# A change to a kernel

A Trainium2 kernel in raw Bass. Each change is traced through the code before it is run; then its result is given, and at the end why.

## The inputs

From the reference program:

~~~python
kernel_name = 'mk_hybrid_d1_jaxref_r8_26ca5f'
~~~

The reference program's inputs, by name, type and shape:

~~~text
L0_attn_a_x: float32 [16, 256, 128]
L0_attn_a_log_A_real: float32 [128, 64]
L0_attn_a_A_imag: float32 [128, 64]
L0_attn_a_C_re: float32 [128, 64]
L0_attn_a_C_im: float32 [128, 64]
L0_attn_a_log_dt: float32 [128]
L0_attn_a_D: float32 [128]
L0_attn_a_ln_w: float32 [128]
L0_attn_a_ln_b: float32 [128]
L0_attn_b_Wqkv: float32 [128, 384]
L0_attn_b_Wout: float32 [128, 128]
L0_ffn_gate_w: float32 [128, 8]
L0_ffn_gate_b: float32 [8]
L0_ffn_w1: float32 [8, 128, 512]
L0_ffn_b1: float32 [8, 512]
L0_ffn_w2: float32 [8, 512, 128]
L0_ffn_b2: float32 [8, 128]
L0_ffn_ws1: float32 [128, 512]
L0_ffn_bs1: float32 [512]
L0_ffn_ws2: float32 [512, 128]
L0_ffn_bs2: float32 [128]
~~~

## The kernel

This version passes the check below. Parts that the changes do not touch are left out, as marked.

~~~python
from contextlib import ExitStack
import numpy as np
import concourse.bass as bass
from concourse import mybir
ALU = mybir.AluOpType
ACT = mybir.ActivationFunctionType
AX = mybir.AxisListType
F32 = mybir.dt.float32
F16 = mybir.dt.float16
BF16 = mybir.dt.bfloat16
I32 = mybir.dt.int32
P = 128
D = 128
NB, SEQ = 16, 256
NT = NB * SEQ // P
TPB = SEQ // P
BANK = 512
EPS = 1e-5
NM = 64
LF = 16
NFFT = 2 * SEQ
NFT = NFFT // P
CB = BANK // D
NCG = NB // CB
ROUND = 12582912.0
TWO_PI_HI = 6.28125
TWO_PI_LO = 2 * np.pi - TWO_PI_HI
TURN = 6.283185
NE, HID = 8, 512
NX = NE + 1
MT = HID // P
GT = BANK // P
NG = NT // GT
WS = 1024.0
UN = 8
TS = 2 * P
SLOTS = 2 * NT * P // TS + NE
ROW = 2 * D + 2
NH, HD = 16, 8
GH, HG = 4, 4
WQ = 64.0
LOGIT = WQ * WQ * HD ** 0.5
LOWEST = -3.0e38
ARENA = 22 * 1024 + 512
class Bag:
    pass
def norm_statistics(dve, link, stats, m):
    me, mo = stats[:, :, 1], stats[:, :, 4]
    se, so = stats[:, :, 2], stats[:, :, 5]
    dve.tensor_tensor(m.a, me, mo, ALU.add)
    dve.tensor_tensor(m.d, me, mo, ALU.subtract)
    link(dve.tensor_tensor(m.s, se, so, ALU.add))
    dve.tensor_scalar(m.mean, m.a, 0.5, None, ALU.mult)
    dve.tensor_tensor(m.q, m.d, m.d, ALU.mult)
    link(dve.tensor_scalar(m.s, m.s, 1.0 / D, EPS, ALU.mult, ALU.add))
    return dve.scalar_tensor_tensor(m.vareps, m.q, 0.25, m.s, ALU.mult, ALU.add)
def rows_of(buffer, first, last):
    m = Bag()
    m.a, m.d, m.s, m.q, m.mean, m.vareps, m.rstd, m.nmr = (buffer[:, i, first:last] for i in range(8))
    return m
def stage_semaphores(nc, ctx, prefix):
    taken = []
    def sem(name):
        taken.append(nc.alloc_semaphore(name=prefix + name))
        return taken[-1]
    def clear():
        nc.clear_and_free_semaphores(taken)
        nc.all_engine_barrier()
    ctx.callback(clear)
    return sem
def weight_jobs(t):
    jobs = []
    for e in range(NX):
        jobs.append((t.dram["w1"][e], t.W1H[:, e, :], t.W1L[:, e, :], HID, WS))
        jobs.append((t.dram["w2"][e].rearrange("(m p) d -> p m d", p=P), t.W2H[:, e], t.W2L[:, e], HID, WS))
    jobs.append((t.dram["gate_w"], t.GWH, t.GWL, NE, WS))
    for k in range(2):
        s = slice(HG * k, HG * k + HG)
        jobs.append((t.dram["w_qk"][:, s, :], t.QKWH[:, s, :], t.QKWL[:, s, :], HG * P, WQ))
    jobs.append((t.dram["w_vo"], t.VOWH, t.VOWL, 2 * D, WQ))
    return jobs
def conv_stage(nc, t):
    with ExitStack() as ctx:
# ... lines 84 to 86 left out
        def carve(*shape):
            n = int(np.prod(shape))
            v = scratch[:, at[0]:at[0] + n]
            at[0] += n
            if len(shape) == 2:
                v = v.rearrange("p (a b) -> p a b", b=shape[1])
            if len(shape) == 3:
                v = v.rearrange("p (a b c) -> p a b c", b=shape[1], c=shape[2])
            return v
        FW = carve(TPB, NFFT)
        IV = carve(NFT, SEQ)
        PRM = carve(6, D)
        WLN = carve(2, D)
        OFF = carve(4)
        DCOL = carve(1)
        KEEP = carve(2)
        TMP = carve(24, D)
# ... lines 104 to 106 left out
        KCH = carve(SEQ)
        KLAG = carve(TPB, D)
        SPK = carve(4, 2, D)
        WHOLEB = t.XN[:, 0:LF, :]
        KDIG = PHR
        M4 = [v.rearrange("p a h -> p (a h)").rearrange("p (k n) -> p k n", n=BANK) for v in (KQ, PHR)]
        YS = scratch[:, mag_at:mag_at + 2 * NFT * BANK].rearrange("p (k n) -> p k n", n=BANK)
        RN = SINB.rearrange("p a h -> p (a h)").rearrange("p (k n) -> p k n", n=BANK)
        XN = t.XN
        ps = t.psum
# ... lines 117 to 131 left out
        NS = len(t.STG)
# ... lines 133 to 135 left out
        def staged(i):
            v = t.STG[i % NS][:, 0:jobs[i][3]]
            return v.rearrange("p (m d) -> p m d", d=D) if len(jobs[i][1].shape) == 3 else v
        EARLY = NS
# ... lines 140 to 142 left out
        C_RE, C_IM, LAR, AIM, LDT, DT = 2, 3, 0, 1, 4, 5
# ... lines 144 to 150 left out
            def load(i):
                if i >= NS:
                    sp.wait_ge(low, i - NS + 1)
                sp.dma_start(staged(i), jobs[i][0]).then_inc(job_in[i % NS], 16)
# ... lines 155 to 169 left out
            def link(ins):
                link.n += 1
                ins.then_inc(pool_step, 1)
                pool.wait_ge(pool_step, link.n)
# ... lines 174 to 198 left out
            def sums(g, k):
                pool.wait_ge(prod_ready, 2 * g + k + 1)
                if g >= 2:
                    pool.wait_ge(inv_mm, 2 * (g - 1))
                ys = YS[:, NFT * (g % 2) + k, :]
                yi = YS[:, NFT * (g % 2) + 2 + k, :]
                nc.gpsimd.tensor_tensor(ys, M4[k][:, 0, :], M4[k][:, 1, :], ALU.subtract)
                nc.gpsimd.tensor_tensor(yi, M4[k][:, 2, :], M4[k][:, 3, :], ALU.add).then_inc(ys_ready, 1)
            def root(g):
                s = slice(8 * g, 8 * g + 8)
                pool.wait_ge(r_var, g + 1)
                nc.gpsimd.tensor_tensor(m.rstd[:, s], m.vareps[:, s], t.MHALF[:, 0:8], ALU.pow).then_inc(r_rstd, 1)
            def finish(g):
                for tt in range(TPB if g < NCG - 1 else 1):
                    pool.wait_ge(scaled, 2 * g + tt + 1)
                    rn = RN[:, 2 * (g % 2) + tt, :].rearrange("p (b h) -> p b h", h=D)
                    res = t.RES[:, 2 * CB * g + tt:2 * CB * (g + 1):2, :]
                    link(nc.gpsimd.tensor_tensor(rn, rn, WLN[:, 1:2, :].broadcast_to([P, CB, D]), ALU.add))
                    nc.gpsimd.tensor_tensor(res, res, rn, ALU.add).then_inc(res_ready, 1)
# ... lines 218 to 254 left out
            def split_high(portion):
                for i in portion:
                    act.wait_ge(job_in[i % NS], 16 * (i // NS + 1))
                    nc.scalar.activation(jobs[i][1], staged(i), ACT.Copy, scale=jobs[i][4]).then_inc(high, 1)
# ... lines 259 to 264 left out
            def normalise(g):
                act.wait_ge(x_nmr, g + 1)
                for i in range(TPB * CB * g, TPB * CB * (g + 1)):
                    ins = nc.scalar.activation(XN[:, i, :], t.RES[:, i, :], ACT.Identity,
                                               bias=m.nmr[:, i:i + 1], scale=m.rstd[:, i:i + 1])
                ins.then_inc(xn_ready, 1)
# ... lines 271 to 296 left out
            def forward(g, k):
                n = 2 * g + k
                if n >= 2:
                    pe.wait_ge(prod_ready, n - 1)
                for i, ft in enumerate((k, 2 + k)):
                    for st in range(TPB):
                        ins = pe.matmul(ps[2 * (n % 2) + i], FW[:, st, P * ft:P * ft + P],
                                        XN[:, 2 * CB * g + st:2 * CB * (g + 1):2, :], start=(st == 0), stop=(st == TPB - 1))
                ins.then_inc(fwd_mm, 1)
            def inverse(g):
                pe.wait_ge(ys_ready, 2 * g + 2)
                for tt in range(TPB):
                    if g >= 2:
                        pe.wait_ge(rn_ready, 2 * (g - 2) + tt + 1)
                    for ft in range(NFT):
                        ins = pe.matmul(ps[6 - 2 * (g % 2) + tt], IV[:, ft, P * tt:P * tt + P], YS[:, NFT * (g % 2) + ft, :],
                                        start=(ft == 0), stop=(ft == NFT - 1))
                    ins.then_inc(inv_mm, 1)
# ... lines 315 to 348 left out
        def _(dve):
            def link(ins):
                link.n += 1
                ins.then_inc(dve_step, 1)
                dve.wait_ge(dve_step, link.n)
            link.n = 0
            tt_, ts, stt = dve.tensor_tensor, dve.tensor_scalar, dve.scalar_tensor_tensor
            def turn_rest(phase, whole):
                link(ts(whole, phase, ROUND, -ROUND, ALU.add, ALU.add))
                return tt_(phase, phase, whole, ALU.subtract)
            EA, DTC = PRM[:, LAR, :], PRM[:, DT, :]
            AR, R1, R16, E1R, SN = (TMP[:, i, :] for i in (0, 1, 2, 3, 4))
            CS = TMP[:, 5, :]
# ... lines 362 to 384 left out
            CRE, CIM, AIMC = PRM[:, C_RE, :], PRM[:, C_IM, :], PRM[:, AIM, :]
            dve.wait_ge(mags, 1)
            dve.wait_ge(sines, 2)
            EXD = MAG2[:, 1, :]
# ... lines 389 to 416 left out
            def x_statistics(g):
                tiles = slice(TPB * CB * g, TPB * CB * (g + 1))
                for i in range(tiles.start, tiles.stop):
                    ins = dve.bn_stats(t.STATS[:, i, :], t.RES[:, i, :])
                link(ins)
                norm_statistics(dve, link, t.STATS[:, tiles, :], rows_of(t.NRM, tiles.start, tiles.stop)).then_inc(x_var, 1)
            def x_offsets(g):
                m = rows_of(t.NRM, TPB * CB * g, TPB * CB * (g + 1))
                dve.wait_ge(x_rstd, g + 1)
                stt(m.nmr, m.mean, -1.0, m.rstd, ALU.mult, ALU.mult).then_inc(x_nmr, 1)
            def split_low(portion):
                for i in portion:
                    dve.wait_ge(high, i + 1)
                    stt(jobs[i][2], staged(i), jobs[i][4], jobs[i][1], ALU.mult, ALU.subtract).then_inc(low, 1)
# ... lines 431 to 449 left out
            FA, FB, FD = SPK[:, 0], SPK[:, 1], SPK[:, 2]
# ... lines 451 to 456 left out
            def wide(f):
                return f.rearrange("p (o h) -> p o h", o=1).broadcast_to([P, CB, D])
            def products(g, k):
                n = 2 * g + k
                dve.wait_ge(fwd_mm, n + 1)
                if n >= 2:
                    dve.wait_ge(ys_ready, n - 1)
                re = ps[2 * (n % 2)].rearrange("p (b h) -> p b h", h=D)
                im = ps[2 * (n % 2) + 1].rearrange("p (b h) -> p b h", h=D)
                out = M4[k].rearrange("p k (b h) -> p k b h", h=D)
                tt_(out[:, 0], re, wide(FA[:, k, :]), ALU.mult)
                tt_(out[:, 1], im, wide(FB[:, k, :]), ALU.mult)
                tt_(out[:, 2], re, wide(FB[:, k, :]), ALU.mult)
                tt_(out[:, 3], im, wide(FD[:, k, :]), ALU.mult).then_inc(prod_ready, 1)
            def statistics(g):
                for tt in range(TPB):
                    dve.wait_ge(inv_mm, 2 * g + tt + 1)
                    for b in range(CB):
                        ins = dve.bn_stats(t.STATS[:, 4 * tt + b, :], ps[6 - 2 * (g % 2) + tt][:, D * b:D * b + D])
                link(ins)
                mg = rows_of(t.NRM, NT + 8 * g, NT + 8 * g + 8)
                norm_statistics(dve, link, t.STATS[:, 0:8, :], mg).then_inc(r_var, 1)
                dve.wait_ge(r_rstd, g + 1)
                stt(mg.nmr, mg.mean, -1.0, mg.rstd, ALU.mult, ALU.mult).then_inc(r_nmr, 1)
            def scale(g):
                for tt in range(TPB):
                    dve.wait_ge(rn_ready, 2 * g + tt + 1)
                    rn = RN[:, 2 * (g % 2) + tt, :].rearrange("p (b h) -> p b h", h=D)
                    tt_(rn, rn, WLN[:, 0:1, :].broadcast_to([P, CB, D]), ALU.mult).then_inc(scaled, 1)
            def residual_statistics(g):
                dve.wait_ge(res_ready, 2 * g + 2 if g < NCG - 1 else 2 * g + 1)
                for i in range(TPB * CB * g, TPB * CB * (g + 1)):
                    dve.bn_stats(t.RSTATS[:, i, :], t.RES[:, i, :])
# ... lines 490 to 510 left out
CHUNK = 2 * GT
# ... lines 512 to 515 left out
    part = Bag()
    part.low = low
    def tiles(c):
        return slice(CHUNK * c, CHUNK * c + CHUNK)
    def gpsimd(pool):
        pool.wait_ge(var, 1)
        for c in range(NT // CHUNK):
            s = tiles(c)
            nc.gpsimd.tensor_tensor(m.rstd[:, s], m.vareps[:, s], t.MHALF[:, s], ALU.pow).then_inc(rstd, 1)
    def tensor(pe):
        for g in range(NG):
            c = g // 2
            pe.wait_ge(xn[c % 2], 2 * (c // 2) + g % 2 + 1)
            if g >= 4:
                pe.wait_ge(low, g - 3)
            for j in range(GT):
                ins = pe.transpose(t.psum[g % 4][:, P * j:P * j + P], t.XN[:, GT * g + j, :], t.ID)
            ins.then_inc(turned, 1)
# ... lines 534 to 547 left out
        def link(ins):
            link.n += 1
            ins.then_inc(dve_step, 1)
            dve.wait_ge(dve_step, link.n)
# ... lines 552 to 567 left out
    part.gpsimd, part.tensor, part.scalar, part.vector = gpsimd, tensor, scalar, vector
    return part
def shared_stage(nc, t, tag):
    with ExitStack() as ctx:
# ... lines 572 to 577 left out
        sent, second = [sem(f"sent{i}") for i in range(2)], sem("second")
        HF = t.arena[:, 0:2 * MT * BANK].rearrange("p (s m n) -> p s m n", m=MT, n=BANK)
        H16 = t.arena[:, 2 * MT * BANK:4 * MT * BANK].bitcast(F16).rearrange("p (s k m n) -> p s k m n", s=2, k=2, m=MT)
        e = NE
        BIAS = t.B1[:, e, :]
        ROWI = t.ROWS.bitcast(I32)
# ... lines 584 to 586 left out
        INC, POS, TEMP = (at[:, i * n:(i + 1) * n].rearrange("p (e t) -> p e t", t=NT) for i in range(5, 8))
        ONE = at[:, 8 * n:9 * n]
        CHOSEN = at[:, 9 * n:9 * n + n // 2].bitcast(F16).rearrange("p (e t) -> p e t", t=NT)
        S = at[:, 10 * n:10 * n + 8 * NT].rearrange("p (k t) -> p k t", t=NT)
        M1, M2, MV, GAP, DEN, PK = (S[:, i, :] for i in range(6))
        E8 = at[:, 11 * n:11 * n + 8 * NE].rearrange("p (k e) -> p k e", e=NE)
        LASTS, COUNT, TILES, UPTO, SHIFT = (E8[:, i, :] for i in range(5))
        CMP = at[0:1, 12 * n:12 * n + SLOTS * NE].rearrange("p (s e) -> p s e", e=NE)
        EIDF = at[0:1, 12 * n + SLOTS * NE:12 * n + SLOTS * (NE + 1)]
        block = ctx.enter_context(nc.Block())
        def wide(v):
            return v.rearrange("p (t o) -> p t o", o=1).broadcast_to([P, NT, NE])
        HALVES = [slice(NT // 2 * h, NT // 2 * (h + 1)) for h in range(2)]
        @block.gpsimd
        def _(pool):
# ... lines 602 to 609 left out
            for k in range(2):
                pool.wait_ge(placed, k + 1)
                for h, s in enumerate(HALVES):
                    if k == 1:
                        pool.wait_ge(sent[h], 16 * NT // 2)
                        nc.gpsimd.iota(ROWI[:, s, ROW // 2 - 1], pattern=[[P, NT // 2]], base=NT * P + NT // 2 * P * h,
                                       channel_multiplier=1).then_inc(second, 1)
                        pool.wait_ge(second, h + 1)
                    for i in range(NT // 2 * h, NT // 2 * (h + 1)):
                        nc.gpsimd.indirect_dma_start(xs, bass.IndirectOffsetOnAxis(ap=t.PLACE[:, k, i:i + 1], axis=0),
# ... lines 620 to 623 left out
        def _(pe):
# ... lines 625 to 634 left out
            def up(g):
                for m in range(MT):
                    pe.wait_ge(hidden, MT * g + m + 1)
                    ms, xs = slice(P * m, P * m + P), slice(BANK * g, BANK * (g + 1))
                    pe.matmul(t.psum[m], t.W1H[:, e, ms], t.XTH[:, xs], start=True, stop=False)
                    pe.matmul(t.psum[m], t.W1H[:, e, ms], t.XTL[:, xs], start=False, stop=False)
                    pe.matmul(t.psum[m], t.W1L[:, e, ms], t.XTH[:, xs], start=False, stop=True).then_inc(up_mm, 1)
            def down(g):
                pe.wait_ge(split, g + 3)
                pe.wait_ge(merged, g + 1)
                for j in range(GT):
                    out = t.psum[4 + g % 2][:, D * j:D * j + D]
                    pe.matmul(out, t.ONES16[0:2, :], t.B2P[0:2, e, :], start=True, stop=False)
                    for m in range(MT):
                        js = slice(P * j, P * j + P)
                        hh, hl = H16[:, g % 2, 0, m, js], H16[:, g % 2, 1, m, js]
                        pe.matmul(out, hh, t.W2H[:, e, m, :], start=False, stop=False)
                        pe.matmul(out, hh, t.W2L[:, e, m, :], start=False, stop=False)
# ... lines 653 to 678 left out
            def link(ins):
                link.n += 1
                ins.then_inc(dve_step, 1)
                dve.wait_ge(dve_step, link.n)
# ... lines 683 to 685 left out
            def first_of_largest(out, logits, largest):
                link(dve.tensor_reduce(largest, logits, AX.X, ALU.max))
                link(tt(EQ, logits, wide(largest), ALU.is_equal))
                link(tt(V, EQ, rank, ALU.mult))
                link(dve.tensor_reduce(MV, V, AX.X, ALU.max))
                link(tt(out, V, wide(MV), ALU.is_equal))
# ... lines 692 to 741 left out
            def split_step(g):
                dve.wait_ge(down_mm, g + 1)
                dve.wait_ge(hidden, MT * g + 2 * MT)
                dve.tensor_copy(H16[:, g % 2, 0], HF[:, g % 2]).then_inc(high, 1)
                dve.wait_ge(high, g + 1)
                dve.tensor_tensor(H16[:, g % 2, 1], HF[:, g % 2], H16[:, g % 2, 0], ALU.subtract).then_inc(split, 1)
            def merge_step(g):
                dve.wait_ge(down_mm, g + 3)
                res = t.RES[:, GT * g:GT * g + GT, :]
                stt(res, t.psum[4 + g % 2].rearrange("p (j d) -> p j d", d=D), 1.0 / WS, res, ALU.mult, ALU.add).then_inc(merged, 1)
# ... lines 752 to 756 left out
def routed_stage(nc, t, tag, store=None):
    with ExitStack() as ctx:
        sem = stage_semaphores(nc, ctx, f"s{tag}_")
        at = [0]
        def carve(dt, *shape):
            n = int(np.prod(shape))
            words = n if dt == F32 else n // 2
            v = t.arena[:, at[0]:at[0] + words]
            at[0] += words
            v = v if dt == F32 else v.bitcast(dt)
            names = "abcde"[:len(shape)]
            if len(shape) > 1:
                v = v.rearrange(f"p ({' '.join(names)}) -> p {' '.join(names)}", **dict(zip(names, shape)))
            return v
        NHALF = TS // P
        CT = 8
        SLOT = [carve(F16, NHALF, ROW) for _ in range(UN)]
        XST = [carve(F16, 2, TS) for _ in range(2)]
        HF = [carve(F32, MT, TS) for _ in range(2)]
        H16 = [carve(F16, 2, MT, TS) for _ in range(4)]
        Y = [carve(F32, NHALF, D) for _ in range(4)]
        BIAS = [carve(F32, MT) for _ in range(4)]
        BACK = [carve(F32, 2, CT, D) for _ in range(2)]
# ... lines 780 to 785 left out
        ps = t.psum
        UP = [t.psum_all[:, 2 + 2 * i:4 + 2 * i, :].rearrange("p b (m n) -> p (b m) n", n=TS) for i in range(2)]
        bias_set, second_weighted = sem("bias_set"), sem("second_weighted")
        block = ctx.enter_context(nc.Block())
        def after(eng, s, n):
            if not (isinstance(n, int) and n <= 0):
                eng.wait_ge(s, n)
        def rounds(eng, body):
            body(0, True, False)
            with eng.Fori(1, SLOTS // UN - 1) as k:
                body(k, False, False)
            body(SLOTS // UN - 1, False, True)
        def written(k, i):
            return k * (16 * NHALF * UN // 4) + 16 * NHALF * (i // 4 + 1)
        names = [0]
        def expert_values(eng, k, table):
            names[0] += 1
            regs = [eng.alloc_register(f"{tag}_experts{names[0]}_{i}") for i in range(UN)]
            eng.load(regs, t.EID[0:1, table, k, :])
            return [eng.snap(r, min_val=0, max_val=NE - 1) for r in regs]
        @block.sync
        def _(sp):
            tiles = xs.rearrange("(s h p) r -> s p h r", p=P, h=NHALF)
            def body(k, first, last):
                for i in range(UN):
                    after(sp, y_out[i % 4], written(k, i) - 16 * NHALF * (UN // 4))
                    sp.dma_start(SLOT[i].bitcast(I32), tiles[k * UN + i]).then_inc(slot_in[i], 16)
# ... lines 813 to 816 left out
            def fetch(c):
                for k in range(2):
                    sp.dma_start(BACK[c % 2][:, k], rows[:, k, CT * c:CT * c + CT]).then_inc(back_in[c % 2], 16)
# ... lines 820 to 831 left out
        def _(pool):
            def body(k, first, last):
                for i in range(UN):
                    after(pool, gated, k * UN + i)
                    after(pool, y_set, k * UN + i + 1)
                    nc.gpsimd.tensor_tensor(t.GATE[:, 0:1], t.MHALF[:, 0:1], t.MHALF[:, 0:1], ALU.add).then_inc(gated, 1)
                    for h in range(NHALF):
                        target = SLOT[i].bitcast(I32)[:, h, ROW // 2 - 1:ROW // 2]
                        nc.gpsimd.indirect_dma_start(yo, bass.IndirectOffsetOnAxis(ap=target, axis=0), Y[i % 4][:, h], None,
                                                     bounds_check=2 * NT * P - 1, oob_is_err=False).then_inc(y_out[i % 4], 16)
            rounds(pool, body)
        @block.tensor
        def _(pe):
            def turn(k, i):
                n = k * UN + i
                after(pe, slot_in[i], 16 * k + 16)
                after(pe, xt_set, n - 1)
                for part in range(2):
                    for h in range(NHALF):
                        at = TS * part + P * h
                        ins = pe.transpose(ps[i % 2].bitcast(F16)[:, at:at + P],
                                           SLOT[i][:, h, P * part:P * part + P], t.ID16)
                ins.then_inc(turned, 1)
            def up(k, i, e):
                n = k * UN + i
                after(pe, xt_set, n + 1)
                after(pe, hidden, n - 1)
                for m in range(MT):
                    out, ms = UP[i % 2][:, m, :], slice(P * m, P * m + P)
                    pe.matmul(out, t.W1H[:, e, ms], XST[i % 2][:, 0], start=True, stop=False)
                    pe.matmul(out, t.W1H[:, e, ms], XST[i % 2][:, 1], start=False, stop=False)
                    ins = pe.matmul(out, t.W1L[:, e, ms], XST[i % 2][:, 0], start=False, stop=True)
                ins.then_inc(up_mm, 1)
            def down(k, i, e):
# ... lines 866 to 868 left out
                for h in range(NHALF):
                    out = ps[6 + i % 2][:, D * h:D * h + D]
                    pe.matmul(out, t.ONES16[0:2, :], t.B2P[0:2, e, :], start=True, stop=False)
                    for m in range(MT):
                        hh, hl = (H16[i % 4][:, part, m, P * h:P * h + P] for part in range(2))
                        pe.matmul(out, hh, t.W2L[:, e, m, :], start=False, stop=False)
                        pe.matmul(out, hh, t.W2H[:, e, m, :], start=False, stop=False)
                        ins = pe.matmul(out, hl, t.W2H[:, e, m, :], start=False, stop=(m == MT - 1))
                ins.then_inc(down_mm, 1)
            def body(k, first, last):
                mine = expert_values(pe, k, 0)
                late = expert_values(pe, k, 1)
                if first:
                    turn(0, 0)
                for i in range(UN):
                    if not (last and i == UN - 1):
                        turn(k if i < UN - 1 else k + 1, (i + 1) % UN)
                    up(k, i, mine[i])
                    if not (first and i < 2):
                        down(k, i - 2, late[i])
                if last:
                    down(k, UN - 2, mine[UN - 2])
                    down(k, UN - 1, mine[UN - 1])
            rounds(pe, body)
        @block.scalar
        def _(act):
            def take(k, i):
                n = k * UN + i
                after(act, turned, n + 1)
                after(act, up_mm, n - 1)
                nc.scalar.activation(XST[i % 2], ps[i % 2].bitcast(F16)[:, 0:2 * TS].rearrange("p (k n) -> p k n", n=TS),
                                     ACT.Copy).then_inc(xt_set, 1)
            def body(k, first, last):
                if first:
                    take(0, 0)
                for i in range(UN):
                    n = k * UN + i
                    if not (last and i == UN - 1):
                        take(k if i < UN - 1 else k + 1, (i + 1) % UN)
                    after(act, bias_set, n + 1)
                    after(act, split, n - 1)
                    after(act, up_mm, n + 1)
                    for m in range(MT):
                        ins = nc.scalar.activation(HF[i % 2][:, m], UP[i % 2][:, m], ACT.Gelu,
                                                   bias=BIAS[i % 4][:, m:m + 1], scale=1.0 / WS)
                    ins.then_inc(hidden, 1)
# ... lines 915 to 923 left out
        def _(dve):
            def take_out(k, i):
                n = k * UN + i
                after(dve, down_mm, n + 1)
                after(dve, y_out[i % 4], written(k, i) - 16 * NHALF)
                dve.tensor_copy(Y[i % 4], ps[6 + i % 2][:, 0:NHALF * D].rearrange("p (h d) -> p h d", d=D)).then_inc(y_set, 1)
            def fetch_bias(i, e):
                dve.tensor_copy(BIAS[i % 4], t.B1[:, e, :]).then_inc(bias_set, 1)
            def body(k, first, last):
                ahead = expert_values(dve, k, 2)
                if first:
                    for i, e in enumerate(expert_values(dve, 0, 0)[0:2]):
                        fetch_bias(i, e)
                for i in range(UN):
                    n = k * UN + i
                    after(dve, hidden, n + 1)
                    after(dve, down_mm, n - 3)
                    dve.tensor_copy(H16[i % 4][:, 0], HF[i % 2]).then_inc(high, 1)
                    dve.wait_ge(high, n + 1)
                    dve.tensor_tensor(H16[i % 4][:, 1], HF[i % 2], H16[i % 4][:, 0], ALU.subtract).then_inc(split, 1)
                    if not (last and i >= UN - 2):
                        fetch_bias(i + 2, ahead[i])
                    if not (first and i < 2):
                        take_out(k, i - 2)
                if last:
                    take_out(k, UN - 2)
                    take_out(k, UN - 1)
# ... lines 951 to 966 left out
def attention_stage(nc, t):
    with ExitStack() as ctx:
# ... lines 969 to 971 left out
        def carve(dt, *shape):
            n = int(np.prod(shape))
            words = n if dt == F32 else n // 2
            v = t.arena[:, at[0]:at[0] + words]
            at[0] += words
            v = v if dt == F32 else v.bitcast(dt)
            names = "abcde"[:len(shape)]
            if len(shape) > 1:
                v = v.rearrange(f"p ({' '.join(names)}) -> p {' '.join(names)}", **dict(zip(names, shape)))
            return v
        QPAD = [carve(F16, HG, GH, SEQ) for _ in range(2)]
        KST = [carve(F16, HG, SEQ) for _ in range(2)]
        QST = carve(F16, HG, SEQ)
        HI = carve(F16, 2, SEQ)
        V32 = [carve(F32, TPB, NH, 32) for _ in range(2)]
        PR = [carve(F32, 3, BANK) for _ in range(2)]
        OT = [carve(F32, HG, SEQ) for _ in range(2)]
        ATT = carve(F32, TPB, D)
        ATH, ATL = carve(F16, SEQ), carve(F16, SEQ)
        MX = carve(F32, 2, TPB, GH, 2)
        M16 = carve(F16, 2, TPB, GH, 2, 2)
        MROW = [carve(F16, SEQ) for _ in range(2)]
        RC = carve(F32, TPB, NH)
        IDB, MASKB, MASKT = carve(BF16, P), carve(BF16, GH, P), carve(BF16, GH, P)
        ID16 = t.ID16
        CWF, CRF = carve(F32, 2 * HG, P), carve(F32, SEQ)
        CW, CR = carve(F16, 2 * HG, P), carve(F16, SEQ)
        LOWROW = t.LOW
        XH = t.XTH.rearrange("p (b n) -> p b n", n=SEQ)
        XL = t.XTL.rearrange("p (b n) -> p b n", n=SEQ)
        RESB = t.RES.rearrange("p (b t) d -> p b (t d)", t=TPB)
        ps = t.psum
        (consts_in, cleared, masks, cast, ready, m_high, rc_set) = (sem(n) for n in (
            "consts_in", "cleared", "masks", "cast", "ready", "m_high", "rc_set"))
        (proj, v_mm, hi, parts, vset, m_mm, m_red, m16, mt_mm, mrow_set) = (sem(n) for n in (
            "proj", "v_mm", "hi", "parts", "vset", "m_mm", "m_red", "m16", "mt_mm", "mrow_set"))
        qpad_in, mrow_in = [sem(f"qpad_in{h}") for h in range(2)], [sem(f"mrow_in{h}") for h in range(2)]
        (st_mm, exps, av_mm, ot_set, ft_mm, att, fa_mm, att_hi, att_lo, fo_mm, added) = (sem(n) for n in (
            "st_mm", "exps", "av_mm", "ot_set", "ft_mm", "att", "fa_mm", "att_hi", "att_lo", "fo_mm", "added"))
        block = ctx.enter_context(nc.Block())
        def after(eng, s, n):
            if not (isinstance(n, int) and n <= 0):
                eng.wait_ge(s, n)
        def steps(body):
            def peeled(b):
                body(b, b % 2, (0 <= b < NB, -1 <= b < NB - 1, b < NB - 2, 1 <= b, 2 <= b))
            return peeled, lambda b, q: body(b, q, (True, True, True, True, True))
        def pipeline(eng, body):
            peeled, full = steps(body)
            for b in range(-2, 2):
                peeled(b)
            with eng.Fori(0, (NB - 4) // 2) as k:
                for i in range(2):
                    full(2 * k + (2 + i), i)
            for b in range(NB - 2, NB + 1):
                peeled(b)
        @block.sync
        def _(sp):
            sp.dma_start(CWF[0:3], t.dram["cw"]).then_inc(consts_in, 16)
            sp.dma_start(CRF[0:3], t.dram["cr"]).then_inc(consts_in, 16)
            sp.wait_ge(ready, 1)
            def spread_q(c, r, h):
                after(sp, parts, 8 * c + 4 * h + 4)
                for g in range(GH):
                    q = slice(32 * g, 32 * g + 32)
                    sp.dma_start(QPAD[r][q, 2 * h:2 * h + 2, g, :], QST[q, 2 * h:2 * h + 2, :]).then_inc(qpad_in[h], 16)
            def spread_m(c, r, h):
                after(sp, mrow_set, 2 * c + h + 1)
                for g in range(GH):
                    for part in range(2):
                        row, src = 32 * g + 26 + part, 4 * g + 2 * part
                        sp.dma_start(QPAD[r][row:row + 1, 2 * h:2 * h + 2, g, :],
                                     MROW[h][src:src + 2, :]).then_inc(mrow_in[h], 16)
            def body(b, q, stages):
                second, first, projections, output, finished = stages
                if second:
                    spread_m(b, q, 1)
                if projections:
                    spread_q(b + 2, q, 0)
                if first:
                    spread_m(b + 1, 1 - q, 0)
                if projections:
                    spread_q(b + 2, q, 1)
            pipeline(sp, body)
        @block.gpsimd
        def _(pool):
            norm.gpsimd(pool)
            words = [v.rearrange("p G g n -> p (G g n)").bitcast(F32) for v in QPAD]
            for v in (words[0], words[1], V32[0], V32[1], IDB, MASKB, MASKT):
                nc.gpsimd.memset(v, 0.0).then_inc(cleared, 1)
            pool.wait_ge(cleared, 7)
            for v in V32:
                nc.gpsimd.memset(v[:, :, :, 8:9], 1.0).then_inc(masks, 1)
            nc.gpsimd.affine_select(out=IDB, in_=IDB, compare_op=ALU.not_equal, fill=1.0, base=0,
# ... lines 1066 to 1071 left out
        def _(pe):
            def project(c, G):
                for k in range(2):
                    out = ps[0][:, SEQ * k:SEQ * k + SEQ]
                    for i, (w, x) in enumerate(((t.QKWH, XH), (t.QKWH, XL), (t.QKWL, XH))):
                        pe.matmul(out, w[:, HG * k + G, :], x[:, c, :], start=(i == 0), stop=False)
                    ins = pe.matmul(out, CW[0:3, HG * k + G, :], CR[0:3, :], start=False, stop=True)
                ins.then_inc(proj, 1)
            def values(c):
                for tile in range(TPB):
                    js = slice(P * tile, P * tile + P)
                    for i, (x, w) in enumerate(((XH, t.VOWH), (XL, t.VOWH), (XH, t.VOWL))):
                        ins = pe.matmul(ps[0][:, js], x[:, c, js], w[:, 0:D], start=(i == 0), stop=(i == 2))
                ins.then_inc(v_mm, 1)
            def maxima(c, r, G, blocks):
                if G % 2 == 0 and 0 in blocks:
                    after(pe, qpad_in[G // 2], 64 * c + 64)
                for k in blocks:
                    n = 3 * G + k
                    bank = ps[2 + n % 2]
                    after(pe, m_red, 12 * c + n - 1)
                    if k == 0:
                        pe.matmul(bank, IDB, MASKB.rearrange("p g n -> p (g n)"), start=True, stop=False)
                        for g in range(GH):
                            ins = pe.matmul(bank[:, P * g:P * g + P], QPAD[r][:, G, g, 0:P], KST[r][:, G, 0:P],
                                            start=False, stop=(g == GH - 1))
                    else:
                        out = bank.rearrange("p (h t n) -> p h t n", t=TPB, n=P)
                        pe.matmul(out[:, :, 1, :], IDB, MASKB[:, 0:2, :], start=True, stop=False, skip_group_check=True)
                        for h in range(2):
                            g = 2 * (k - 1) + h
                            for tile in range(TPB):
                                ins = pe.matmul(out[:, h, tile, :], QPAD[r][:, G, g, P:2 * P],
                                                KST[r][:, G, P * tile:P * tile + P], start=False,
                                                stop=(h == 1 and tile == 1), skip_group_check=True)
                    ins.then_inc(m_mm, 1)
            def turn_maxima(c, h):
                after(pe, m16, 2 * c + h + 1)
                for tile in range(TPB):
                    ins = pe.transpose(ps[0].bitcast(F16)[0:16, P * tile:P * tile + P],
                                       M16[:, h, tile].rearrange("p g c h -> p (g c h)"), ID16)
                ins.then_inc(mt_mm, 1)
            def scores(b, q, G):
                if G % 2 == 0:
                    after(pe, mrow_in[G // 2], 128 * b + 128)
                after(pe, exps, 4 * b + G)
                for a in range(2):
                    out = ps[5 + a].rearrange("p (h t n) -> p h t n", t=TPB, n=P)
                    pe.matmul(out[:, :, 0, :], IDB, MASKT[:, 0:2, :], start=True, stop=False, skip_group_check=True)
                    pe.matmul(ps[5 + a], KST[q][:, G, 0:P], QPAD[q][:, G, 2 * a:2 * a + 2, :], start=False, stop=True,
                              skip_group_check=True)
                pe.matmul(ps[7], IDB, MASKT.rearrange("p g n -> p (g n)"), start=True, stop=False)
                pe.matmul(ps[7], KST[q][:, G, P:2 * P], QPAD[q][:, G, :, P:2 * P], start=False, stop=True).then_inc(st_mm, 1)
            def weigh(b, q, G):
                after(pe, exps, 4 * b + G + 1)
                if G == 0:
                    after(pe, vset, b + 1)
                if G % 2 == 0:
                    after(pe, ot_set, 2 * b - 1 + G // 2)
                half = ps[4][:, SEQ * (G % 2):SEQ * (G % 2) + SEQ]
                for g in range(GH):
                    out = half[32 * g:32 * g + 32, :]
                    early = PR[G % 2][:, g // 2, SEQ * (g % 2):SEQ * (g % 2) + SEQ]
                    late = PR[G % 2][:, 2, P * g:P * g + P]
                    pe.matmul(out, V32[q][:, 0, 4 * G + g, :], early, start=True, stop=False)
                    ins = pe.matmul(out[:, P:2 * P], V32[q][:, 1, 4 * G + g, :], late, start=False, stop=True)
                ins.then_inc(av_mm, 1)
            def turn_back(b, q, tile):
                if tile == 0:
                    after(pe, ot_set, 2 * b + 2)
                    after(pe, added, b)
                else:
                    after(pe, att, 2 * b + 1)
                for G in range(HG):
                    ins = pe.transpose(ps[1][:, P * G:P * G + P], OT[q][:, G, P * tile:P * tile + P], t.ID)
                ins.then_inc(ft_mm, 1)
            def turn_out(b):
                after(pe, att, 2 * b + 2)
                for tile in range(TPB):
                    ins = pe.transpose(ps[1][:, P * tile:P * tile + P], ATT[:, tile, :], t.ID)
                ins.then_inc(fa_mm, 1)
            def project_out(b):
                after(pe, att_lo, b + 1)
                for tile in range(TPB):
                    js, out = slice(P * tile, P * tile + P), slice(SEQ + P * tile, SEQ + P * tile + P)
                    for i, (x, w) in enumerate(((ATH, t.VOWH), (ATL, t.VOWH), (ATH, t.VOWL))):
                        ins = pe.matmul(ps[1][:, out], x[:, js], w[:, D:2 * D], start=(i == 0), stop=(i == 2))
                ins.then_inc(fo_mm, 1)
            def body(b, q, stages):
                second, first, projections, output, finished = stages
                for G in range(HG):
                    if second:
                        scores(b, q, G)
                    if G == 0 and second:
                        after(pe, vset, b + 1)
                        turn_maxima(b, 1)
                    if G == 2 and first:
                        if projections:
                            after(pe, parts, 8 * b + 20)
                        turn_maxima(b + 1, 0)
                    if first:
                        maxima(b + 1, 1 - q, G, (0, 1))
                    if projections:
                        if G % 2 == 0:
                            after(pe, mrow_set, 2 * b + 2 + G // 2)
                        after(pe, parts, 8 * b + 16 + 2 * G)
                        project(b + 2, G)
                    if first:
                        maxima(b + 1, 1 - q, G, (2,))
                    if output:
                        if G < TPB:
                            turn_back(b - 1, 1 - q, G)
                        elif G == 2:
                            turn_out(b - 1)
                        else:
                            project_out(b - 1)
                    if second:
                        weigh(b, q, G)
                    if first and G == HG - 1:
                        if projections:
                            after(pe, parts, 8 * b + 24)
                        after(pe, mrow_set, 2 * b + 3)
                        values(b + 1)
            norm.tensor(pe)
            pe.wait_ge(norm.low, NG)
            pe.wait_ge(cast, 2)
            pe.wait_ge(masks, 5)
            pipeline(pe, body)
        @block.scalar
        def _(act):
            norm.scalar(act)
# ... lines 1203 to 1205 left out
            nc.scalar.activation(RC[0:1, 0, 0:1], t.MHALF[0:1, 0:1], ACT.Exp).then_inc(cast, 1)
            act.wait_ge(cast, 3)
            act.wait_ge(masks, 2)
            act.sem_inc(ready, 1)
            def highs(c, G):
                after(act, proj, 4 * c + G + 1)
                nc.scalar.activation(HI, ps[0].rearrange("p (k n) -> p k n", n=SEQ), ACT.Copy).then_inc(hi, 1)
            def values(c, r):
                after(act, v_mm, c + 1)
                nc.scalar.activation(V32[r][:, :, :, 0:8], ps[0][:, 0:SEQ].rearrange("p (t h d) -> p t h d", t=TPB, d=8),
                                     ACT.Copy).then_inc(vset, 1)
            def maxima_rows(c, h):
                after(act, mt_mm, 2 * c + h + 1)
                after(act, mrow_in[h], 128 * c)
                nc.scalar.activation(MROW[h][0:16, :], ps[0].bitcast(F16)[0:16, 0:SEQ], ACT.Copy).then_inc(mrow_set, 1)
            def expo(b, G):
                after(act, st_mm, 4 * b + G + 1)
                after(act, av_mm, 4 * b + G - 1)
                nc.scalar.activation(PR[G % 2], t.psum_all[:, 5:8, :], ACT.Exp, scale=1.0 / LOGIT).then_inc(exps, 1)
            def take_out(b, q, half):
                after(act, av_mm, 4 * b + 2 * half + 2)
                nc.scalar.activation(OT[q][:, 2 * half:2 * half + 2, :], ps[4].rearrange("p (g n) -> p g n", n=SEQ),
                                     ACT.Copy).then_inc(ot_set, 1)
            def out_high(b):
                after(act, fa_mm, b + 1)
                nc.scalar.activation(ATH, ps[1][:, 0:SEQ], ACT.Copy).then_inc(att_hi, 1)
            def body(b, q, stages):
                second, first, projections, output, finished = stages
                for G in range(HG):
                    if second:
                        expo(b, G)
                    if G == 0 and second:
                        maxima_rows(b, 1)
                    if G == 2 and first:
                        maxima_rows(b + 1, 0)
                    if projections:
                        highs(b + 2, G)
                    if output and G == 2:
                        out_high(b - 1)
                    if second and G % 2 == 1:
                        take_out(b, q, G // 2)
                if first:
                    values(b + 1, 1 - q)
            pipeline(act, body)
        @block.vector
        def _(dve):
            norm.vector(dve)
            tt, ts, stt = dve.tensor_tensor, dve.tensor_scalar, dve.scalar_tensor_tensor
            def split(c, r, G):
                after(dve, hi, 4 * c + G + 1)
                if G % 2 == 0:
                    after(dve, qpad_in[G // 2], 64 * c)
                after(dve, st_mm, 4 * c + G - 7)
                for k, out in enumerate((QST, KST[r])):
                    stt(out[:, G, :], HI[:, k, :], LOWROW[:, k:k + 1], ps[0][:, SEQ * k:SEQ * k + SEQ],
                        ALU.mult, ALU.add).then_inc(parts, 1)
            def reduce(c, G):
                for k in range(3):
                    n = 3 * G + k
                    after(dve, m_mm, 12 * c + n + 1)
                    if k == 0:
                        out, src = MX[:, G // 2, 0, :, G % 2], ps[2 + n % 2].rearrange("p (g n) -> p g n", n=P)
                    else:
                        out, src = MX[:, G // 2, 1, 2 * (k - 1):2 * k, G % 2], ps[2 + n % 2].rearrange("p (g n) -> p g n", n=SEQ)
                    dve.tensor_reduce(out, src, AX.X, ALU.max).then_inc(m_red, 1)
            def split_maxima(c, h):
                after(dve, m_red, 12 * c + 6 * h + 6)
                after(dve, mt_mm, 2 * c + h - 1)
                mx = MX[:, h].rearrange("p t g h -> p (t g) h")
                hi_m, lo_m = (M16[:, h, :, :, i, :].rearrange("p t g h -> p (t g) h") for i in range(2))
                ts(hi_m, mx, -1.0 / 1024, None, ALU.mult).then_inc(m_high, 1)
                after(dve, m_high, 2 * c + h + 1)
                stt(lo_m, mx, -1.0 / 1024, hi_m, ALU.mult, ALU.subtract).then_inc(m16, 1)
            def normalise(b, tile):
                after(dve, ft_mm, 2 * b + tile + 1)
                src = ps[1].rearrange("p (h d) -> p h d", d=32)
                dve.reciprocal(RC[:, tile, :], src[:, :, 8]).then_inc(rc_set, 1)
                dve.wait_ge(rc_set, 2 * b + tile + 1)
                tt(ATT[:, tile, :].rearrange("p (h d) -> p h d", d=8), src[:, :, 0:8],
                   RC[:, tile, :].rearrange("p (h o) -> p h o", o=1).broadcast_to([P, NH, 8]), ALU.mult).then_inc(att, 1)
            def statistics(b):
                for tile in range(TPB):
                    dve.bn_stats(t.RSTATS[:, TPB * b + tile, :], t.RES[:, TPB * b + tile, :])
            def out_low(b):
                after(dve, att_hi, b + 1)
                tt(ATL, ps[1][:, 0:SEQ], ATH, ALU.subtract).then_inc(att_lo, 1)
            def add(b):
                after(dve, fo_mm, b + 1)
                stt(RESB[:, b, :], ps[1][:, SEQ:2 * SEQ], 1.0 / (WQ * WQ), RESB[:, b, :], ALU.mult, ALU.add).then_inc(added, 1)
            def body(b, q, stages):
                second, first, projections, output, finished = stages
                for G in range(HG):
                    if first:
                        reduce(b + 1, G)
                    if finished and G == 2:
                        after(dve, added, b - 1)
                    if projections:
                        split(b + 2, q, G)
                    if finished and G == 2:
                        statistics(b - 2)
                    if first and G % 2 == 1:
                        split_maxima(b + 1, G // 2)
                    if output:
                        if G < TPB:
                            normalise(b - 1, G)
                        elif G == 2:
                            out_low(b - 1)
                        else:
                            add(b - 1)
            pipeline(dve, body)
            dve.wait_ge(added, NB)
            statistics(NB - 1)
def host_tables():
    c = {}
    s = np.arange(SEQ)
    f = np.arange(SEQ)
    ang = 2 * np.pi * np.outer(s, f) / NFFT
    fwd = np.concatenate([np.cos(ang), -np.sin(ang)], 1)
# ... lines 1324 to 1337 left out
    c["rank"] = np.tile(np.arange(NE, 0, -1.0), (P, 1))
    slopes = 2.0 ** (-8.0 / NH * np.arange(1, NH + 1)) * LOGIT / WQ
    cw = np.zeros((3, 2, HG, GH, 32))
    cw[2, 0, :, :, 24:26] = WQ
    high = slopes.astype(np.float16).astype(np.float64)
    cw[0, 1, :, :, 24:26] = high.reshape(HG, GH, 1)
    cw[1, 1, :, :, 24:26] = (slopes - high).astype(np.float16).astype(np.float64).reshape(HG, GH, 1)
    cw[2, 1, :, :, 26:28] = 1024
    c["cw"] = cw.reshape(3, 2 * HG, P)
    c["cr"] = np.stack([np.arange(SEQ), np.arange(SEQ), np.ones(SEQ)])
    c["slotno"] = np.arange(SLOTS).reshape(1, SLOTS)
# ... lines 1349 to 1356 left out
def build(nc, dram):
    with ExitStack() as ctx:
        t = Bag()
        t.dram = dram
        def sb(name, shape, dt=F32):
            return ctx.enter_context(nc.sbuf_tensor(name, shape, dt))
# ... lines 1363 to 1369 left out
        t.psum_all = ctx.enter_context(nc.psum_tensor("banks", [P, 8, BANK], F32))[:]
# ... lines 1371 to 1373 left out
        t.GWH, t.GWL = sb("GWH", [P, NE], F16)[:], sb("GWL", [P, NE], F16)[:]
        t.QKWH, t.QKWL = sb("QKWH", [P, 2 * HG, P], F16)[:], sb("QKWL", [P, 2 * HG, P], F16)[:]
        t.VOWH, t.VOWL = sb("VOWH", [P, 2 * D], F16)[:], sb("VOWL", [P, 2 * D], F16)[:]
        t.XTH, t.XTL = sb("XTH", [P, NT * P], F16)[:], sb("XTL", [P, NT * P], F16)[:]
# ... lines 1378 to 1395 left out
def kernel(**inputs):
    import concourse.bacc as bacc
    from concourse.bass_utils import run_bass_kernel_spmd
    def of(name):
        return np.asarray(inputs["L0_" + name])
    def both(a):
        return np.concatenate([a.T, a.T], 0)
# ... lines 1403 to 1411 left out
    arrays["b2_rows"] = np.broadcast_to(np.concatenate([of("ffn_b2"), of("ffn_bs2")[None]]), (2, NX, D))
    qkv = of("attn_b_Wqkv").reshape(D, 3, HG, GH, 1, HD)
    w_qk = np.zeros((D, 2, HG, GH, 4, HD), np.float32)
    w_qk[:, :, :, :, 0:3] = qkv[:, 0:2]
    arrays["w_qk"] = w_qk.reshape(D, 2 * HG, P)
    arrays["w_vo"] = np.concatenate([of("attn_b_Wqkv")[:, 2 * D:], of("attn_b_Wout")], 1)
    arrays["gate_w"] = of("ffn_gate_w")
# ... lines 1419 to 1421 left out
    dram = {k: nc.dram_tensor("in_" + k, v.shape, F32, kind="ExternalInput").ap() for k, v in arrays.items()}
    for tag in "fg":
        dram["slots" + tag] = nc.dram_tensor("slots_" + tag, (SLOTS * TS, ROW // 2), I32).ap()
        dram["expert_out" + tag] = nc.dram_tensor("expert_out_" + tag, (2 * NT * P, D), F32).ap()
    dram["out"] = nc.dram_tensor("out_x", (NB, SEQ, D), F32, kind="ExternalOutput").ap()
# ... lines 1427 to 1430 left out
~~~

## The check

Each version is built for the chip and then run in the instruction-level simulator with its race detector on. The run must end, and the outputs must be finite and agree with the reference within bounds. A version can fail by a data race, a semaphore race, a deadlock, NaN or inf, wrong values, a read of memory that it has not written, or a refusal by the build. The simulator fills memory that was never written with NaN and refuses most reads of bytes that still belong to an earlier tile. The race detector takes semaphore waits and drains, with what follows from them, as order. Queue order serves between TensorE's matmuls and transposes, except in the row-tile case below; on another engine it does not order a compute instruction's write after an earlier compute instruction's read, whatever the distance. It also counts as data races, when nothing orders them, two engines on one PSUM bank and 32-partition quadrant, reads included; two matmuls from different row tiles of one tiling mode into one bank and quadrant; and two Pool instructions in which different Q7 cores both read or both write the same 16 partitions, the cores being counted from each operand's start partition. A wait on an engine's compute instruction covers its earlier compute instructions. Most reads of SBUF or PSUM bytes last written under another tensor's name are refused, padding included.

## Change 1, to the kernel above

~~~diff
--- before.py
+++ after.py
@@ -1038,10 +1038,9 @@
             def spread_m(c, r, h):
                 after(sp, mrow_set, 2 * c + h + 1)
                 for g in range(GH):
-                    for part in range(2):
-                        row, src = 32 * g + 26 + part, 4 * g + 2 * part
-                        sp.dma_start(QPAD[r][row:row + 1, 2 * h:2 * h + 2, g, :],
-                                     MROW[h][src:src + 2, :]).then_inc(mrow_in[h], 16)
+                    row = 32 * g + 26
+                    sp.dma_start(QPAD[r][row:row + 2, 2 * h:2 * h + 2, g, :],
+                                 MROW[h][4 * g:4 * g + 4, :]).then_inc(mrow_in[h], 16)
             def body(b, q, stages):
                 second, first, projections, output, finished = stages
                 if second:
@@ -1081,7 +1080,7 @@
                 for tile in range(TPB):
                     js = slice(P * tile, P * tile + P)
                     for i, (x, w) in enumerate(((XH, t.VOWH), (XL, t.VOWH), (XH, t.VOWL))):
-                        ins = pe.matmul(ps[0][:, js], x[:, c, js], w[:, 0:D], start=(i == 0), stop=(i == 2))
+                        ins = pe.matmul(ps[1][:, js], x[:, c, js], w[:, 0:D], start=(i == 0), stop=(i == 2))
                 ins.then_inc(v_mm, 1)
             def maxima(c, r, G, blocks):
                 if G % 2 == 0 and 0 in blocks:
@@ -1113,7 +1112,7 @@
                 ins.then_inc(mt_mm, 1)
             def scores(b, q, G):
                 if G % 2 == 0:
-                    after(pe, mrow_in[G // 2], 128 * b + 128)
+                    after(pe, mrow_in[G // 2], 64 * b + 64)
                 after(pe, exps, 4 * b + G)
                 for a in range(2):
                     out = ps[5 + a].rearrange("p (h t n) -> p h t n", t=TPB, n=P)
@@ -1163,7 +1162,9 @@
                     if second:
                         scores(b, q, G)
                     if G == 0 and second:
-                        after(pe, vset, b + 1)
+                        if first:
+                            after(pe, parts, 8 * b + 16)
+                        after(pe, mrow_set, 2 * b + 1)
                         turn_maxima(b, 1)
                     if G == 2 and first:
                         if projections:
@@ -1179,6 +1180,8 @@
                     if first:
                         maxima(b + 1, 1 - q, G, (2,))
                     if output:
+                        if G == 0 and second:
+                            after(pe, vset, b + 1)
                         if G < TPB:
                             turn_back(b - 1, 1 - q, G)
                         elif G == 2:
@@ -1188,9 +1191,7 @@
                     if second:
                         weigh(b, q, G)
                     if first and G == HG - 1:
-                        if projections:
-                            after(pe, parts, 8 * b + 24)
-                        after(pe, mrow_set, 2 * b + 3)
+                        after(pe, added, b)
                         values(b + 1)
             norm.tensor(pe)
             pe.wait_ge(norm.low, NG)
@@ -1212,11 +1213,11 @@
                 nc.scalar.activation(HI, ps[0].rearrange("p (k n) -> p k n", n=SEQ), ACT.Copy).then_inc(hi, 1)
             def values(c, r):
                 after(act, v_mm, c + 1)
-                nc.scalar.activation(V32[r][:, :, :, 0:8], ps[0][:, 0:SEQ].rearrange("p (t h d) -> p t h d", t=TPB, d=8),
+                nc.scalar.activation(V32[r][:, :, :, 0:8], ps[1][:, 0:SEQ].rearrange("p (t h d) -> p t h d", t=TPB, d=8),
                                      ACT.Copy).then_inc(vset, 1)
             def maxima_rows(c, h):
                 after(act, mt_mm, 2 * c + h + 1)
-                after(act, mrow_in[h], 128 * c)
+                after(act, mrow_in[h], 64 * c)
                 nc.scalar.activation(MROW[h][0:16, :], ps[0].bitcast(F16)[0:16, 0:SEQ], ACT.Copy).then_inc(mrow_set, 1)
             def expo(b, G):
                 after(act, st_mm, 4 * b + G + 1)
@@ -1232,12 +1233,12 @@
             def body(b, q, stages):
                 second, first, projections, output, finished = stages
                 for G in range(HG):
-                    if second:
-                        expo(b, G)
                     if G == 0 and second:
                         maxima_rows(b, 1)
                     if G == 2 and first:
                         maxima_rows(b + 1, 0)
+                    if second:
+                        expo(b, G)
                     if projections:
                         highs(b + 2, G)
                     if output and G == 2:
@@ -1299,6 +1300,8 @@
                         reduce(b + 1, G)
                     if finished and G == 2:
                         after(dve, added, b - 1)
+                    if output and G == HG - 1:
+                        add(b - 1)
                     if projections:
                         split(b + 2, q, G)
                     if finished and G == 2:
@@ -1310,8 +1313,6 @@
                             normalise(b - 1, G)
                         elif G == 2:
                             out_low(b - 1)
-                        else:
-                            add(b - 1)
             pipeline(dve, body)
             dve.wait_ge(added, NB)
             statistics(NB - 1)
~~~

### Trace

1. The diff in order.
 - `spread_m`: two one-row DMAs per g become one, `QPAD[r][row:row + 2, 2h:2h+2, g, :]` from `MROW[h][4g:4g+4, :]`; `mrow_in[h]` now rises 64 per call instead of 128.
 - PE `values`: output moves from `ps[0]` to `ps[1]`, columns 0..255.
 - `scores`: wait becomes 64b+64.
 - PE body, G=0: the `vset` wait before `turn_maxima(b, 1)` becomes `parts` 8b+16 (if `first`) and `mrow_set` 2b+1.
 - PE body: a `vset` b+1 wait before `turn_back` at G=0 when `output and second`.
 - PE body: `values(b + 1)` now waits `added` b, not `parts`/`mrow_set`.
 - Act `values` reads `ps[1]`; `maxima_rows` waits 64c.
 - Act body: `maxima_rows` goes ahead of `expo`.
 - DVE body: `add(b - 1)` moves ahead of `split(b + 2, q, 3)`.

2. Does the merged DMA carry the same data? M16 is carved (h, tile, g, c, h2), and `turn_maxima` transposes "p (g c h)", so MROW row = 4g + 2·part + head. The old destination was row 32g+26+part, groups 2h and 2h+1, from rows 4g+2·part and the next. The new destination, walked as (part, group, n), takes source rows 4g, 4g+1, 4g+2, 4g+3: identical mapping. For g=3 the rows are 122..123 and the source is 12..15, within the 16 written.

3. Is its shape legal? Destination is [2, 2, 256] and source [4, 256], both 1024 fp16 elements. The partition sits in dim 0 on each side and later dims are in-row steps, as the Trainium skill's DMA page demands. Its engine-count rule gives k=2 for slowest dims 2 and 4, so each engine takes one destination row and two source rows. The earlier form already paired [1, 2, 256] with [2, 256], though squeezing the unit dim makes that match easier. Whether the builder insists on equal shapes is not printed; this remains a small residual risk.

4. Counts on `mrow_in[h]`: four DMAs of 16 make 64 per c. `scores(0, 0)` waits 64, `scores(5, 2)` 384, `scores(15, 2)` 1024. `maxima_rows(c, h)` waits 64c before rewriting MROW[h], so all reads through c-1 are finished. The batch for c+1 starts only after `mrow_set` of c+1, itself behind 64(c+1); no early increments from a later batch can fill a threshold. The skill's warning about two DMAs sharing a semaphore therefore does not bite, as each wait is for the whole batch.

5. Bank 0: who still uses it? `project` (read by `highs` and `split`) and `turn_maxima` (read by `maxima_rows`).
 - Before `turn_maxima(b, 1)`: the last writer was `project(b+1, 3)`, whose DVE reads end at parts 8(b+2) = 8b+16. For b=0 that is 16. `maxima_rows(b, 0)` is increment 2b+1. Both are awaited.
 - b=15 has `first` false, so the parts wait is absent; the last `project(15, 3)` was covered at b=14 by 8·14+16 = 128, the total. Between them only `turn_maxima(15, 0)` wrote, covered by `mrow_set` 31.
 - G=0 `project` still waits `mrow_set` 2b+2; G=2 waits 2b+3.

6. At b=14 `projections` is false: does `turn_maxima(15, 0)` overwrite bank 0 while Act reads row set (14, 1)? `scores(14, q, 2)` precedes it and waits `mrow_in[1]` 960, which needs spread_m(14, 1), which waited `mrow_set` 30, exactly that read. The suspicion falls away.

7. Bank 1 before `values(b + 1)`: earlier users are `turn_back`, `turn_out`, `project_out`, read by `normalise`, `out_high`, `out_low`, `add`. `added` b is `add(b - 1)`, the last reader, and it also follows `att_lo` and `att_hi`. At b=-1 no attention use exists, and PE waited `norm.low` NG first. At b=0 no add exists; `values(1)` must follow Act's read of `values(0)`. `weigh(0, 0, 0)` waits `vset` 1 earlier in that body, which orders it.

8. Bank 1 after `values`: the next writer is `turn_back(b - 1, ·, 0)` in the next body, and the new wait `after(pe, vset, b + 1)` stands before it. b=1 waits 2, b=7 waits 8, b=15 waits 16. At b=16 `second` is false and no wait is issued; the final `values(15)` came in body 14 and was awaited in body 15. DVE's next bank 1 read is behind `ft_mm`, so Act and DVE never meet there.

9. Accumulation bits: `values` writes two groups to disjoint columns of bank 1, one after the other, each opened by `start=(i == 0)`. The first is complete when the second clears the bank's bits, so nothing is lost.

10. Could the Act reorder deadlock? `maxima_rows(b, 1)` needs `mt_mm` 2b+2. PE issues that after `scores(b, 0)`, which needs exps 4b and `mrow_in[0]`, all from body b-1; m16 2b+2 also comes from DVE body b-1. It needs no `expo(b, 0)`. At G=2, `scores(b, 2)` needs exps 4b+2, already issued at G=0 and 1, and `mrow_in[1]` from row set (b, 1); `turn_maxima(b + 1, 0)` after it needs m16 2b+3 from DVE G=1. That DVE work needs m_mm, hi and st_mm of G≤1, and nothing of G=2. `expo(b, 2)` then follows freely.

11. Could the new DVE order hang? `add(b - 1)` at G=3 waits fo_mm b. PE reaches `project_out` after `project(b+2, 3)`, needing parts 8b+22 from DVE G=2, and `maxima` block 2, needing m_red 12c+10 from `reduce(b+1, 3)`, which precedes `add`. `att_lo` comes from G=2. Then PE's `weigh(b, 3)` needs exps only, and `values` needs `added`. No instruction ahead of `add` needs `values` of that body. `split(b+2, 3)` waits st_mm 4b+4, issued before.

12. Did anything lean on `add` being last? `statistics(b-2)` waits `added` b-1 itself; the RES slice differs. MX rewrites by `reduce(b+1, 0)` follow `m_mm` behind PE's m16 2b+2 wait. V32[1-q] is rewritten after v_mm, behind `weigh(b-1)` in PE order. `spread_m` writes QPAD rows 26, 27 only after the half's maxima, through mrow_set.

13. Weighing: every moved access has its order. The riskiest new access is `values` into `ps[1]`, closed by `after(pe, added, b)` ahead and `after(pe, vset, b + 1)` behind it. What remains is the unseen shape check on the merged DMA. The forecast is a pass.

Verdict before the run: it passes the check (chance of passing: 85 in 100).

### Result

The version passed the check.

## Why change 1 passed

A near version failed with a data race:

~~~text
PsumBankConflict: PSUM bank conflict (core 0): DVE READ(banks) and the earlier PE WRITE(banks) both use PSUM bank 1, partitions 0-31, and nothing orders them: the earlier instruction is PE instruction #3036 and engine DVE is only synchronized with PE instructions through #3022.
Prior Instruction I-7384 :  PE Matmult out=[dt.float32@banks_set+640:[[4096, 128], [1, 128]]] in=[dt.float16@VOWL_set:[[256, 128], [1, 128]], dt.float16@XTH_set+640:[[4096, 128], [1, 128]]] start_tensor_calc=False stop_tensor_calc=True tile_size=(128, 128) tile_position=(0, 0)  update:S[a_v_mm]++1
[cut]
~~~

From that version to this one:

~~~diff
--- before.py
+++ after.py
@@ -1192,4 +1192,5 @@
                         weigh(b, q, G)
                     if first and G == HG - 1:
+                        after(pe, added, b)
                         values(b + 1)
             norm.tensor(pe)
@@ -1300,4 +1301,6 @@
                     if finished and G == 2:
                         after(dve, added, b - 1)
+                    if output and G == HG - 1:
+                        add(b - 1)
                     if projections:
                         split(b + 2, q, G)
@@ -1311,6 +1314,4 @@
                         elif G == 2:
                             out_low(b - 1)
-                        else:
-                            add(b - 1)
             pipeline(dve, body)
             dve.wait_ge(added, NB)
~~~

The easiest place to break was PSUM bank 1. The change moves `values` there, where `turn_back`, `turn_out` and `project_out` already write, and where `add(b - 1)` is the last reader through `ps[1][:, SEQ:2 * SEQ]`. `values` writes columns 0 to 255 and `add` reads 256 to 511: disjoint bytes, but one bank, and the checker's rule, like the PSUM page's, goes by bank and quadrant. The line that holds it is `after(pe, added, b)` before `values(b + 1)`.

The near version lacked that wait. Its message names a PE Matmult on `VOWL` and `XTH` into bank 1, updating `a_v_mm`, which is `values`, and a DVE read of bank 1 that nothing orders after it. The reader is likely `add`; the message does not name the instruction. There `add` followed `split(b + 2, q, 3)` and waited only `fo_mm`, an earlier PE increment.

Moving `add` ahead of `split` does not by itself order the two. It lets PE wait for `added` after less DVE work. On the other side, `after(pe, vset, b + 1)` keeps the next `turn_back` off bank 1 until the scalar engine has read the values.

On a chip. No chip run of this version is shown, and a pass in the simulator leaves that open.

The trace in hindsight. The forecast was right. Step 7 decided it: `added` b is the last bank 1 reader, and the near version without that wait raced. Step 5 is imprecise in "Between them only `turn_maxima(15, 0)` wrote": after the wait for 128 parts `turn_maxima(14, 1)` writes bank 0 too, and `mrow_set` 31 covers the read of both. Its counts are right. Step 12 holds where it says "MX rewrites by `reduce(b+1, 0)` follow `m_mm` behind PE's m16 2b+2 wait": `maxima(b + 1, 1 - q, 0, (0, 1))` is issued after `turn_maxima(b, 1)`, which makes that wait. The open doubt of step 3, whether the builder takes [2, 2, 256] from [4, 256], is settled by the run.

To carry over. When matmul output moves to another PSUM bank, find that bank's last reader on every engine, even at disjoint columns, and check that the writer waits on that reader's own increment or on a later one that covers the read, not on the matmul before it.
